# A change to a kernel

A Trainium2 kernel in Tile. Each change is traced through the code before it is run; then its result is given, and at the end why.

## The inputs

From the reference program:

~~~python
kernel_name = 'mk_metaformer_d2_conv_nhwc96_c05b38'
~~~

The reference program's inputs, by name, type and shape:

~~~text
x: float32 [8, 128, 128, 96]
L0_conv_w1: float32 [192, 96]
L0_conv_soa1_scale: float32 [1]
L0_conv_soa1_bias: float32 [1]
L0_conv_cw0: float32 [16, 9, 192, 2]
L0_conv_cw1: float32 [8, 4, 192, 2]
L0_conv_cw2: float32 [24, 13, 192, 2]
L0_conv_sp_w: float32 [48, 96]
L0_conv_bn_gamma: float32 [48]
L0_conv_bn_beta: float32 [48]
L0_conv_bn_mean: float32 [48]
L0_conv_bn_var: float32 [48]
L0_conv_fc1: float32 [36, 144]
L0_conv_mlp_scale: float32 [1]
L0_conv_mlp_bias: float32 [1]
L0_conv_fc2: float32 [576, 36]
L0_conv_w2: float32 [96, 192]
L0_ffn_W1: float32 [384, 96]
L0_ffn_b1: float32 [384]
L0_ffn_W2: float32 [96, 384]
L0_ffn_b2: float32 [96]
L1_conv_w1: float32 [192, 96]
L1_conv_soa1_scale: float32 [1]
L1_conv_soa1_bias: float32 [1]
L1_conv_cw0: float32 [16, 9, 192, 2]
L1_conv_cw1: float32 [8, 4, 192, 2]
L1_conv_cw2: float32 [24, 13, 192, 2]
L1_conv_sp_w: float32 [48, 96]
L1_conv_bn_gamma: float32 [48]
L1_conv_bn_beta: float32 [48]
L1_conv_bn_mean: float32 [48]
L1_conv_bn_var: float32 [48]
L1_conv_fc1: float32 [36, 144]
L1_conv_mlp_scale: float32 [1]
L1_conv_mlp_bias: float32 [1]
L1_conv_fc2: float32 [576, 36]
L1_conv_w2: float32 [96, 192]
L1_ffn_W1: float32 [384, 96]
L1_ffn_b1: float32 [384]
L1_ffn_W2: float32 [96, 384]
L1_ffn_b2: float32 [96]
~~~

## The kernel

This version passes the check below. Parts that the changes do not touch are left out, as marked.

~~~python
from contextlib import ExitStack
import numpy as np
import concourse.bass as bass
import concourse.tile as tile
from concourse import mybir
from concourse._compat import with_exitstack
from concourse.masks import make_identity
F32 = mybir.dt.float32
F16 = mybir.dt.float16
F8 = mybir.dt.float8e5
AF = mybir.ActivationFunctionType
ALU = mybir.AluOpType
AX = mybir.AxisListType
PSUM = bass.MemoryType.PSUM
DRAM = bass.MemoryType.DRAM
B, H, W, C = 8, 128, 128, 96
M = 2 * C
NS = 3
SC = 48
RHID = 36
HID = 4 * C
NKW = W // 2 + 1
HH = H // 2
SCALES = ((16, 9), (8, 4), (24, 13))
NHS = sum(h for h, _ in SCALES)
NWS = sum(w for _, w in SCALES)
NG = 2 * NHS
GP = 112
RG = 8
RH = RG // 2
NRG = H // RG
KC = 4
NKC = NKW // KC
PACK = NKC // 2
GK = 68
UM = 48
UN = 8
NU = NG // UN
NA, NY = 3, 3
LAG = 3
UAHEAD, UPAUSE, UEND = 3, 18, 36
EVENTS_AFTER = ("P", 9)
WE = M + SC
NORM_ACT, NORM_ACT_TAIL = (4, 5, 6, 7), (1, 3, 4, 5, 6, 7)
CAST_ACT, CAST_ACT_TAIL = (0, 1, 2), (0,)
SD_POOL_RAMP = ((0, 1),)
TICK = (
    ("P", 0, 3), ("F", 7, 1), ("S", 6, 0), ("P", 3, 1), ("S", 22, -2), ("S", 2, 1),
    ("S", 23, -2), ("P", 1, 2), ("F", 8, 1), ("S", 3, 1), ("S", 7, 0), ("F", 12, 0),
    ("F", 13, 0), ("S", 8, 0), ("S", 16, -1), ("P", 4, 1), ("P", 12, -1), ("P", 13, -1),
    ("F", 0, 2), ("S", 17, -1), ("F", 14, 0), ("N", 0, 0), ("P", 5, 0), ("S", 9, 0),
    ("F", 9, 1), ("N", 1, 0), ("S", 18, -1), ("F", 15, 0), ("P", 14, -1), ("S", 19, -1),
    ("F", 10, 1), ("S", 0, 3), ("P", 15, -1), ("N", 2, 0), ("P", 16, -1), ("S", 10, 0),
    ("F", 16, 0), ("P", 6, 0), ("S", 11, 0), ("P", 17, -1), ("P", 7, 0), ("S", 12, 0),
    ("S", 4, 1), ("F", 11, 1), ("P", 18, -1), ("P", 8, 0), ("P", 19, -1), ("P", 2, 2),
    ("F", 17, 0), ("P", 20, -1), ("S", 20, -1), ("S", 5, 1), ("F", 18, 0), ("S", 13, 0),
    ("F", 1, 2), ("P", 9, 0), ("S", 21, -1), ("P", 10, 0), ("S", 1, 2), ("F", 2, 2),
    ("F", 3, 2), ("P", 11, 0), ("S", 14, 0), ("S", 15, 0), ("F", 4, 2), ("F", 5, 2),
    ("F", 6, 2),
)
GATE = {
    1: ((19, 0), (30, 1), (41, 2), (50, 3), (55, 4), (58, 5), (63, 6)),
    2: ((3, 7), (19, 8), (27, 9), (35, 10)),
}
RISE = (
    ("F", 7, 1), ("P", 1, 2), ("P", 0, 3), ("P", 13, -1), ("U", 0, 0), ("F", 12, 0),
    ("P", 3, 1), ("P", 5, 0), ("N", 0, 0), ("U", 1, 0), ("P", 4, 1), ("F", 13, 0),
    ("U", 2, 0), ("P", 14, -1), ("P", 6, 0), ("P", 15, -1), ("F", 8, 1), ("P", 16, -1),
    ("P", 17, -1), ("F", 14, 0), ("P", 7, 0), ("P", 18, -1), ("F", 9, 1), ("P", 8, 0),
    ("F", 10, 1), ("P", 19, -1), ("P", 20, -1), ("N", 1, 0), ("F", 15, 0), ("F", 11, 1),
    ("P", 9, 0), ("F", 0, 3), ("P", 10, 0), ("P", 11, 0), ("F", 16, 0), ("F", 1, 2),
    ("F", 2, 2), ("N", 2, 0), ("F", 3, 2), ("F", 17, 0), ("P", 12, 0), ("P", 2, 2),
    ("F", 4, 2), ("F", 5, 2), ("F", 18, 0), ("F", 6, 2),
)
RISE_GATE = {
    1: ((8, 0), (25, 1), (29, 2), (37, 3), (38, 4), (42, 5), (45, 6)),
    2: ((7, 7), (24, 8), (30, 9), (32, 10)),
}
FALL = (
    ("S", 14, -1), ("F", 0, 2), ("S", 6, 0), ("F", 17, -1), ("S", 1, 1), ("S", 19, -2),
    ("S", 0, 2), ("F", 7, 1), ("S", 7, 0), ("F", 18, -1), ("F", 8, 1), ("S", 23, -3),
    ("S", 2, 1), ("S", 15, -1), ("F", 12, 0), ("S", 3, 1), ("N", 0, 0), ("S", 20, -2),
    ("S", 16, -1), ("S", 8, 0), ("S", 21, -2), ("S", 9, 0), ("S", 17, -1), ("S", 10, 0),
    ("S", 18, -1), ("F", 1, 2), ("N", 1, 0), ("F", 9, 1), ("S", 11, 0), ("S", 12, 0),
    ("F", 13, 0), ("F", 10, 1), ("S", 13, 0), ("N", 2, 0), ("F", 14, 0), ("S", 4, 1),
    ("F", 2, 2), ("F", 15, 0), ("S", 5, 1), ("F", 3, 2), ("F", 4, 2), ("F", 16, 0),
    ("S", 22, -2), ("F", 11, 1), ("F", 5, 2), ("F", 6, 2),
)
RAMP = (
    ("U", 0, 0), ("P", 0, 4), ("P", 13, 0), ("U", 1, 0), ("P", 20, -1), ("P", 7, 1),
    ("P", 1, 4), ("U", 2, 0), ("P", 3, 2), ("P", 4, 2), ("P", 8, 1), ("N", 1, -1),
    ("P", 14, 0), ("N", 0, 0), ("N", 2, -1), ("P", 2, 3), ("P", 9, 1), ("P", 10, 1),
    ("P", 15, 0), ("P", 11, 1), ("P", 16, 0), ("P", 17, 0), ("P", 18, 0), ("P", 19, 0),
    ("P", 5, 2), ("P", 12, 1), ("P", 6, 2),
)
TAIL = (
    ("N", 1, -1), ("S", 14, -2), ("S", 20, -3), ("S", 15, -2), ("S", 8, -1), ("S", 21, -3),
    ("S", 0, 2), ("S", 9, -1), ("S", 16, -2), ("S", 17, -2), ("N", 2, -1), ("S", 10, -1),
    ("S", 4, 0), ("S", 5, 0), ("S", 18, -2), ("S", 22, -3), ("S", 1, 1), ("S", 2, 1),
    ("S", 19, -2), ("S", 3, 1), ("S", 11, -1), ("N", 0, 0), ("S", 12, -1), ("S", 6, 0),
    ("S", 7, 0), ("S", 23, -3), ("S", 13, -1),
)
RAMP_BANKS = {
    "pa0": 0, "pa1": 1, "pw0": 2, "pw1": 2, "pt_a": 1, "ps_u": 0, "ps_v0": 3, "ps_v1": 4,
}
BANKS = {
    "ps_g": 4, "ph": 3, "pl": 4, "pa0": 1, "pa1": 0, "pw0": 0, "pw1": 0, "pt_a": 0,
    "pf0": 1, "pf1": 0, "py0": 2, "py1": 2, "pz0": 3, "pz1": 4, "pi0": 3, "pi1": 4,
    "ps_r0": 3, "ps_r1": 4, "pt_c": 1, "pm0": 2, "pm1": 2, "pm2": 0, "po": 1, "px": 3,
    "pg": 3,
}
RISE_BANKS = {
    "ps_g": 3, "ph": 3, "pl": 3, "pa0": 2, "pa1": 0, "pw0": 0, "pw1": 2, "pt_a": 2,
    "pf0": 0, "pf1": 2, "py0": 1, "py1": 1, "pz0": 3, "pz1": 4, "pi0": 3, "pi1": 4,
    "px": 3, "pg": 3, "ps_u": 0, "ps_v0": 3, "ps_v1": 4,
}
FALL_BANKS = {
    "pf0": 0, "pf1": 2, "py0": 1, "py1": 1, "pz0": 3, "pz1": 4, "pi0": 3, "pi1": 4,
    "ps_r0": 3, "ps_r1": 4, "pt_c": 0, "pm0": 1, "pm1": 2, "pm2": 0, "po": 2, "px": 4,
}
TAIL_BANKS = {
    "ps_r0": 3, "ps_r1": 4, "pt_c": 0, "pm0": 0, "pm1": 2, "pm2": 2, "po": 1,
}
LAYER_INS = (
    "conv_w1", "conv_soa1_scale", "conv_soa1_bias", "cw", "conv_sp_w", "conv_bn_gamma",
    "conv_bn_beta", "conv_bn_mean", "conv_bn_var", "conv_fc1", "conv_mlp_scale",
    "conv_mlp_bias", "conv_fc2", "conv_w2", "ffn_W1", "ffn_b1", "ffn_W2", "ffn_b2",
)
def _cubic(t, a=-0.75):
    t = abs(t)
    if t <= 1.0:
        return (a + 2) * t**3 - (a + 3) * t**2 + 1.0
    if t < 2.0:
        return a * t**3 - 5 * a * t**2 + 8 * a * t - 4 * a
    return 0.0
def _resize_mat(old, new):
    m = np.zeros((new, old), np.float32)
    for j in range(new):
        s = j * (old - 1) / (new - 1)
        f = int(np.floor(s))
        for k in range(-1, 3):
            m[j, min(max(f + k, 0), old - 1)] += _cubic(s - (f + k))
    return m
def _constants():
    n = np.arange(128)
# ... lines 146 to 157 left out
    for p in range(2):
        c, s = cos[:HH, p:HH:2].copy(), -sin[:HH, p:HH:2]
        two = np.full((1, HH // 2), 2.0)
        if p == 0:
# ... lines 162 to 185 left out
    for i in range(M // UM):
        rw4[32 * i : 32 * i + NWS] = rw
    made = dict(
        dft=f_w, fwd=np.stack(fwd, 1), inv=np.stack(inv, 1), idft=d, rh=rh2, rw=rw4,
        fwd0=fwd0, inv0=inv0, rh0=rh0.reshape(GP, 128),
    )
    return {k: np.ascontiguousarray(v, dtype=np.float32) for k, v in made.items()}
def _bc(ap, n):
    p, a = ap.shape
    return ap.unsqueeze(2).to_broadcast([p, a, n])
def _bc_mid(ap, n):
    p, a = ap.shape
    return ap.unsqueeze(1).to_broadcast([p, n, a])
@with_exitstack
def metaformer_kernel(ctx: ExitStack, tc: tile.TileContext, x, cst, layers, out):
    nc = tc.nc
    mm = nc.tensor.matmul
    dram = ctx.enter_context(tc.tile_pool(name="dram", bufs=1, space=DRAM))
    const = ctx.enter_context(tc.tile_pool(name="const", bufs=1))
    pp = ctx.enter_context(tc.tile_pool(name="psum", bufs=1, space=PSUM))
    banks = dict(BANKS, ps_w=3)
    on_act, on_pool = {}, {}
    def bank2(name):
        return pp.tile([128, 2, 512], F32, name=name, tag=f"d{banks[name]}")
    def bank1(name):
        return pp.tile([128, 512], F32, name=name, tag=f"s{banks[name]}")
    nc.scalar.preload_act_table_set("natural_log_exp_and_others")
    ident = const.tile([128, 128], F32, name="ident")
    make_identity(nc, ident)
    ident8 = const.tile([128, 128], F8, name="ident8")
    nc.vector.tensor_copy(ident8, ident, saturate=False)
    kt = {}
    def constants(*names):
        for k in names:
            kt[k] = const.tile(list(cst[k].shape), F32, name=f"k_{k}")
            nc.sync.dma_start(kt[k], cst[k])
    ones = const.tile([128, 1], F32, name="ones")
    nc.vector.memset(ones, 1.0)
    mid = [dram.tile([W, H, C], F32, name=f"mid{b}") for b in range(B)]
    u_d = [dram.tile([NKW, GP, M], F32, name=f"u_d{l}") for l in range(len(layers))]
    a_d = [dram.tile([128, HH, 2, M], F32, name=f"a_d{i}") for i in range(NA)]
    y_d = [dram.tile([128, HH, 2, C], F32, name=f"y_d{i}") for i in range(NY)]
    def load_filters(l, p):
        cws[l] = us.tile([128, UM, NG], F32, name="cw")
        for i in range(M // UM):
            nc.sync.dma_start(cws[l][32 * i : 32 * i + NWS], p["cw"][:, i * UM : (i + 1) * UM, :])
    def filters(i):
        l, n0 = i // NU, i % NU * UN
        pu = bank2("ps_u")
        pss = [pu[:NKW, i, : UN * UM] for i in range(2)]
        pss += [bank1(f"ps_v{i}")[:NKW, : UN * UM] for i in range(2)]
        for i in range(M // UM):
            mm(
                pss[i].rearrange("p (n m) -> p n m", m=UM),
                kt["rw"][32 * i : 32 * i + NWS],
                cws[l][32 * i : 32 * i + NWS, :, n0 : n0 + UN].rearrange("p m n -> p n m"),
                start=True,
                stop=True,
            )
        yield
        u = us.tile([NKW, UN, M], F32, name="u", bufs=3)
        uv = u.rearrange("p n (i m) -> p i n m", m=UM)
        for i, ps in enumerate(pss):
            o = ps.rearrange("p (n m) -> p n m", m=UM)
            if i < 2:
                nc.scalar.copy(uv[:, i], o)
            else:
                nc.vector.tensor_copy(uv[:, i], o)
# ... lines 254 to 258 left out
    def padding(l):
        dst = u_d[l][:, NHS:64, :].rearrange("k (a n) m -> k a (n m)", n=4)
        nc.sync.dma_start(dst, _bc_mid(pad, 4))
    K1 = C + 1
    temps = [{}, {}]
    def load(l, name, shape, view):
        temps[l][name] = us.tile(shape, F32, name=name)
        nc.sync.dma_start(temps[l][name], view)
        return temps[l][name]
    def kept(l, name, shape, dtype=F32):
        wts[l][name] = const.tile(shape, dtype, name=f"{name}_{l}")
        return wts[l][name]
    def row(v, n):
        return v.partition_broadcast(n)
    def projection_weights(l, p):
        bva = load(l, "bva", [K1, SC], row(p["conv_bn_var"], K1))
# ... lines 275 to 277 left out
        raw = us.tile([C, WE], F32, name="raw")
# ... lines 279 to 287 left out
        bns = us.tile([K1, SC], F32, name="bns")
        t0 = us.tile([K1, SC], F32, name="bn_t0")
# ... lines 290 to 298 left out
        cen = us.tile([C, C], F32, name="cen")
# ... lines 300 to 312 left out
    def other_weights(l, p):
        wt = wts[l]
        fc1g = load(l, "fc1g", [C, RHID], p["conv_fc1"][:C, :])
        fc1s = us.tile([2 * SC, RHID], F32, name="fc1s")
# ... lines 317 to 376 left out
    xTs = [const.tile([C + 1, RG, 128], F32, name=f"xT{i}") for i in range(2)]
    for t in xTs:
        nc.vector.memset(t[C:], 1.0)
    rwT = const.tile([C, 2, 128], F32, name="rwT")
    nc.vector.memset(rwT, 0.0)
    eps = const.tile([128, 2, RG], F32, name="eps")
    for i, e in enumerate((1e-6, 1e-5)):
        nc.vector.memset(eps[:, i], e)
    ab = ctx.enter_context(tc.tile_pool(name="ab", bufs=2))
    early = ExitStack()
    us = early.enter_context(tc.tile_pool(name="us", bufs=1))
    pad = us.tile([NKW, 4 * M], F32, name="pad")
    nc.gpsimd.memset(pad, 0.0)
    def rows(ap, g, s):
        v = ap.rearrange("(a w) (s h) c -> w a s h c", a=2, s=2)
        return v[:, :, s, g * RH : (g + 1) * RH, :]
    def pixel_rows(ap, g, p, a):
        v = ap.rearrange("(a w) (s h) c -> w a s (h c)", a=2, s=2)
        h = g * RH + 2 * p
        return v[:, a, :, h * C : (h + 2) * C]
    class Norms:
        def __init__(self):
            self.st, self.slots = None, []
        def stats(self, slot, xt):
            if self.st is None:
                self.st = ab.tile([128, 2, RG, 6], F32, name="st")
            for j in range(RG):
                nc.vector.bn_stats(self.st[:, slot, j, :], xt[:, j, :])
            self.slots.append(slot)
            return self
        def steps(self):
            if not self.slots:
                yield from [None] * 3
                return
            sl = slice(min(self.slots), max(self.slots) + 1)
            def new(name):
                return ab.tile([128, 2, RG], F32, name=f"n_{name}")
# ... lines 414 to 417 left out
            sm = ab.tile([128, 2, RG, 2], F32, name="n_sm")
# ... lines 419 to 437 left out
        def __init__(self, l, b):
            self.l, self.b, self.wt = l, b, wts[l]
            self.n = l * B + b
            self.src = x[b] if l == 0 else mid[b]
            self.dst = out[b] if l == len(layers) - 1 else mid[b]
            self.a, self.y = a_d[self.n % NA], y_d[self.n % NY]
    def pixels(jb, g):
        wt = jb.wt
        xt = ab.tile([128, 2, 2, 2 * C], F32, name="xt", bufs=3)
        for p in range(2):
            for a in range(2):
                nc.sync.dma_start(xt[64 * p : 64 * p + 64, a], pixel_rows(jb.src, g, p, a))
        yield
        if g == 0:
            jb.gs = ab.tile([C, NRG], F32, name="gs")
            jb.acc = ab.tile([128, 4, SC], F32, name="acc")
        xt = xt.rearrange("p a s (j c) -> p (a s j) c", c=C)
        nm = norms[-1].stats(0, xt)
        yield
        rs = nm.rs[:, 0]
        xn = ab.tile([128, RG, C], F32, name="xn_a")
        nc.gpsimd.tensor_tensor(xn, xt, _bc(rs, C), ALU.mult)
        yield
        pt = bank2("pt_a").rearrange("p a (r t) -> p (a r) t", t=128)[:C]
        for j in range(RG):
            nc.tensor.transpose(pt[:, j, :], xn[:, j, :], ident)
        yield
        xT = xTs[g % 2]
        nc.scalar.activation(xT[:C], pt, AF.Copy, accum_out=jb.gs[:, g : g + 1])
        yield
        sds = []
        for j in range(2):
            pw = bank2(f"pw{j}")[:, :, : 2 * WE]
            for a in range(2):
                for i in range(2):
                    o = pw[:, a, i * WE : (i + 1) * WE]
                    mm(o, xT[:, 4 * a + 2 * i + j, :], wt["w1"], start=True, stop=True)
            yield
            r = ab.tile([128, 2, 2, WE], F32, name="r")
            nc.scalar.activation(r.rearrange("p a s c -> p a (s c)"), pw, AF.Relu)
            yield
            xs = ab.tile([128, 2, 2, M], F32, name="xs")
            nc.scalar.activation(xs, r[:, :, :, :M], AF.Square)
            yield
            rc = r[:, :, :, M:].rearrange("p a s c -> p (a s) c")
            if g == 0 and j == 0:
                nc.gpsimd.tensor_copy(jb.acc, rc)
            else:
                nc.gpsimd.tensor_tensor(jb.acc, jb.acc, rc, ALU.add)
            yield
            sd = ab.tile([128, 2, 2, M], F32, name="sd")
            for e, op in enumerate((ALU.add, ALU.subtract)):
                on = nc.gpsimd if (j, e) in on_pool["sd"] else nc.vector
                on.tensor_tensor(sd[:, e], xs[:, 0], xs[:, 1], op)
            sds.append(sd)
            yield
        pas = []
        for j, sd in enumerate(sds):
            pa = bank2(f"pa{j}")[:, :, : 2 * M]
            for p in range(2):
                for e in range(2):
                    mm(
                        pa[64 * e : 64 * e + 64, p].rearrange("q (s m) -> q s m", m=M),
                        wt["dft"][64 * p : 64 * p + 64, 64 * e : 64 * e + 64],
                        sd[64 * p : 64 * p + 64, e],
                        start=True,
                        stop=True,
                    )
            pas.append(pa.rearrange("q p (s m) -> q p s m", m=M))
            yield
        at = ab.tile([128, RH, 2, M], F32, name="at")
        av = at.rearrange("q (p j) e m -> q p j e m", j=2)
        for j, pa in enumerate(pas):
            lo = ab.tile([128, 2, M], F32, name="lo")
            nc.scalar.copy(lo, pa[:, :, 1, :])
            yield
            nc.vector.tensor_tensor(av[:, :, j, 0, :], pa[:, :, 0, :], lo, ALU.add)
            nc.vector.tensor_tensor(av[:, :, j, 1, :], pa[:, :, 0, :], lo, ALU.subtract)
            if j == 0:
                yield
        nc.sync.dma_start(jb.a[:, g * RH : (g + 1) * RH], at)
        yield
    def gate(jb):
        wt = jb.wt
        gsum = ab.tile([C, 1], F32, name="gsum", bufs=1)
        nc.vector.tensor_reduce(gsum, jb.gs, AX.X, ALU.add)
        sacc = ab.tile([128, 2, SC], F32, name="sacc", bufs=1)
        nc.vector.tensor_tensor(sacc, jb.acc[:, :2], jb.acc[:, 2:], ALU.add)
        yield
        ps = bank1("ps_g")[: 2 * SC, 0:1]
        mm(ps, sacc.rearrange("p r s -> p (r s)"), ones, start=True, stop=True)
        yield
        ssum = ab.tile([2 * SC, 1], F32, name="ssum", bufs=1)
        nc.vector.tensor_copy(ssum, ps)
        yield
        ph = bank1("ph")[:GK, 0:1]
        mm(ph, wt["fc1g"], gsum, start=True, stop=False)
        mm(ph, wt["fc1s"], ssum, start=False, stop=True)
        yield
        hr = ab.tile([GK, 1], F32, name="hr", bufs=1)
        hm = ab.tile([GK, 1], F32, name="hm", bufs=1)
# ... lines 539 to 542 left out
        pl = bank1("pl")[:C, : 2 * NS]
        for u in range(2):
            for s in range(NS):
                at = s * M + u * C
                mm(
                    pl[:, u * NS + s : u * NS + s + 1], wt["fc2"][:, at : at + C], hm,
                    start=True, stop=True,
                )
        yield
        lv = pl.rearrange("p (u s) -> p u s", s=NS)
        mx = ab.tile([C, 2], F32, name="mx", bufs=1)
        lg = ab.tile([C, 2, NS], F32, name="lg", bufs=1)
# ... lines 555 to 562 left out
        h0 = 0
        for s, (h, _) in enumerate(SCALES):
            to = rwT.rearrange("p u (r h) -> p u r h", r=2)[:, :, :, h0 : h0 + h]
            r, d = (
# ... lines 567 to 570 left out
        yield
        pg = bank1("pg")[:GP, :M]
        for u in range(2):
            nc.tensor.transpose(pg[:, u * C : (u + 1) * C], rwT[:, u, :GP], ident[:C, :C])
        yield
        rw = ab.tile([GP, M], F32, name="rw")
        nc.scalar.copy(rw, pg)
        jb.rw = rw
        yield
    def chunk(k):
        p0, c = (64, k) if k < PACK else (0, k - PACK)
        return k * KC, p0 + c * KC
    def frequencies(jb, k):
        wt = jb.wt
        k0, re = chunk(k)
        im, packed = re + 32, k == PACK
        n = KC + packed
        al = ab.tile([128, 2, KC, M], F32, name="al")
        ut = ab.tile([GP, KC + 1, M], F32, name="ut")
        av = jb.a.rearrange("k h e m -> h e k m")
        for p, first in enumerate((re, im)):
            for e in range(2):
                nc.sync.dma_start(al[64 * p : 64 * p + 64, e], av[:, e, first : first + KC])
        ud = u_d[jb.l].rearrange("k n m -> n k m")
        nc.sync.dma_start(ut[:, 1:], ud[:, k0 : k0 + KC])
        if packed:
            nc.sync.dma_start(ut[:, :1], ud[:, NKW - 1 :])
        yield
        nc.gpsimd.tensor_tensor(ut[:, -n:], ut[:, -n:], _bc_mid(jb.rw, n), ALU.mult)
        if packed:
            nc.vector.tensor_scalar(al[:HH, 0, 0, :], al[:HH, 0, 0, :], wt["dc"], None, ALU.add)
        yield
        alf = al.rearrange("p e k m -> p e (k m)")
        utf = ut.rearrange("p k m -> p (k m)")
        def filter_mm(j):
            pf = bank2(f"pf{j // 2}")
            for t in range(1 if packed and j == 0 else 0, 3):
                c0 = (j + 1) * M + 128 * t
                for i in range(2):
                    mm(
                        pf[:, i, t * 128 : (t + 1) * 128],
                        utf[64 * i : 64 * i + NHS, c0 : c0 + 128],
                        kt["rh"][64 * i : 64 * i + NHS, :],
                        start=True,
                        stop=True,
                    )
            return pf
        def filter_mm_packed():
            px = bank1("px").rearrange("p (t f) -> p t f", t=2)
            for t in range(2):
                pv = px[:, t, :256].rearrange("p (i b k) -> p i b k", b=2, k=HH // 2)
                for b in range(2):
                    c0 = (1 - b) * M + 128 * t
                    mm(
                        pv[:, :, b, :], utf[:, c0 : c0 + 128],
                        kt["rh0"].rearrange("p (i k) -> p i k", k=HH // 2),
                        start=True, stop=True,
                    )
            return px
        def fft_mm(j):
            py = bank2(f"py{j // 2}").rearrange("p a (b e k) -> p (a b) e k", e=2, k=128)
            pack = packed and j == 0
            for t in (0, 2, 1) if pack else range(3):
                c0 = j * M + 128 * t
                for e in range(2):
# ... lines 636 to 638 left out
                        parts = [(0, 64, f0), (64, 128, fe)]
                    for p0, p1, f in parts:
                        mm(py[p0:p1, t, e, :], alf[:, e, c0 + p0 : c0 + p1], f, start=True, stop=True)
            return py.rearrange("p t e (r k) -> p (t e) r k", k=HH)[:, :6]
        def filter_out(pf, px=None):
            cf = ab.tile([128, 2, 3, 128], F32, name="cf")
            pv = pf[:, :, : 3 * 128].rearrange("p r (t f) -> p r t f", f=128)
            if px is None:
                nc.scalar.copy(cf, pv)
                return cf
            xv = px[:, :, :256].rearrange("p t (r f) -> p r t f", f=128)
            nc.scalar.copy(cf[:, :, 0, :], xv[:, :, 0])
            nc.scalar.copy(cf[:64, :, 1, :], xv[:64, :, 1])
            nc.scalar.copy(cf[64:, :, 1, :], pv[64:, :, 1, :])
            nc.scalar.copy(cf[:, :, 2, :], pv[:, :, 2, :])
            return cf
        def products(yv, cf, pack):
            pr = ab.tile([128, 2, 6, 2, HH], F32, name="pr")
            cr, ci = (
                cf[:, i].rearrange("p t f -> p (t f)").rearrange("p (t k) -> p t k", k=HH)
                for i in range(2)
            )
            p0, p1 = pr[:, 0], pr[:, 1]
            crb = cr.unsqueeze(2).to_broadcast([128, 6, 2, HH])
            nc.vector.tensor_tensor(p0, yv, crb, ALU.mult)
            nc.vector.scalar_tensor_tensor(
                p1[:, :, 0, :], yv[:, :, 1, :], -1.0, ci, ALU.mult, ALU.mult
            )
            nc.vector.tensor_tensor(p1[:, :, 1, :], yv[:, :, 0, :], ci, ALU.mult)
            if pack:
                for q, te in ((slice(0, 64), slice(0, 3, 2)), (slice(64, 128), slice(0, 1))):
                    nc.vector.tensor_tensor(
                        p0[q, te, 1, :: HH // 2], yv[q, te, 1, :: HH // 2],
                        ci[q, te, :: HH // 2], ALU.mult,
                    )
            return pr
        def filtered(pr, pack):
            if pack:
                for q, te in ((slice(0, 64), slice(0, 3, 2)), (slice(64, 128), slice(0, 1))):
                    nc.gpsimd.memset(pr[q, 1, te, :, :: HH // 2], 0.0)
            xf = ab.tile([128, 3, 2, 128], F32, name="xf", bufs=3)
            nc.gpsimd.tensor_tensor(
                xf.rearrange("p t e f -> p (t e) f"),
                pr[:, 0].rearrange("p t r k -> p t (r k)"),
                pr[:, 1].rearrange("p t r k -> p t (r k)"),
                ALU.add,
            )
            return xf
        pf0 = filter_mm(0)
        yield
        pf1 = filter_mm(2)
        yield
        px = filter_mm_packed() if packed else None
        yield
        py0 = fft_mm(0)
        yield
        cf0 = filter_out(pf0, px)
        yield
        cf1 = filter_out(pf1)
        yield
        pr0 = products(py0, cf0, packed)
        yield
        xfs = [filtered(pr0, packed)]
        yield
        py1 = fft_mm(2)
        yield
        pr1 = products(py1, cf1, False)
        yield
        xfs.append(filtered(pr1, False))
        yield
        pz = [
            bank1(f"pz{t}")[:, : 4 * C].rearrange("p (j e c) -> p j e c", j=2, e=2)
            for t in range(2)
        ]
        for j, xf in enumerate(xfs):
            for e in range(2):
                for t in range(2):
# ... lines 716 to 729 left out
        zt = ab.tile([128, 2, KC * C], F32, name="zt")
# ... lines 731 to 742 left out
        yo = ab.tile([128, KC * C], F32, name="yo")
        nc.scalar.copy(yo, pi[0][:, : KC * C])
        yield
        yt = ab.tile([128, KC, 2, C], F32, name="yt")
        for s, op in enumerate((ALU.add, ALU.subtract)):
            nc.vector.tensor_tensor(
                yt[:, :, s, :],
# ... lines 750 to 752 left out
            )
        yv = jb.y.rearrange("k h s c -> h k (s c)")
        yi = yt.rearrange("p k s c -> p k (s c)")
        for p, first in enumerate((re, im)):
            nc.sync.dma_start(yv[:, first : first + KC], yi[64 * p : 64 * p + 64])
        yield
    pools = []
    def tokens(jb, g):
        wt = jb.wt
        v = pools[0].tile([128, RH, 2, C], F32, name="v", bufs=3)
        nc.sync.dma_start(v, jb.y[:, g * RH : (g + 1) * RH])
        xr = pools[0].tile([128, 2, RH, C], F32, name="xr", bufs=5)
        for s in range(2):
            nc.sync.dma_start(xr[64 * s : 64 * s + 64], rows(jb.src, g, s))
        yield
        pr = [bank1(f"ps_r{p}")[:, : RH * C] for p in range(2)]
        for p in range(2):
            for s in range(2):
                q = slice(64 * p, 64 * p + 64)
                mm(
                    pr[p][64 * s : 64 * s + 64].rearrange("p (h c) -> p h c", c=C),
                    kt["idft"][q],
                    v[q, :, s, :],
                    start=True,
                    stop=True,
                )
        yield
        xv = xr.rearrange("p a h c -> p a (h c)")
        nc.vector.tensor_tensor(xv, _bc_mid(pr[0], 2), xv, ALU.add)
        for a, op in enumerate((ALU.add, ALU.subtract)):
            nc.vector.tensor_tensor(xv[:, a], xv[:, a], pr[1], op)
        yield
# ... lines 785 to 787 left out
        xn = pools[0].tile([128, RG, C], F8, name="xn_c")
        for h in range(2):
            for j in range(RH * h, RH * h + RH):
                if j in on_act["norm"]:
                    nc.scalar.activation(
                        xn[:, j, :], x8[:, j, :], AF.Identity,
                        bias=nm.nb[:, 1, j : j + 1], scale=nm.rs[:, 1, j : j + 1],
                        saturate=False,
                    )
                else:
                    nc.vector.tensor_scalar(
                        xn[:, j, :], x8[:, j, :], nm.rs[:, 1, j : j + 1], nm.nb[:, 1, j : j + 1],
                        ALU.mult, ALU.add, saturate=False,
                    )
            yield
        pt = bank2("pt_c")[:C]
        for j in range(RG):
            o = pt[:, j // 4, (j % 4) * 128 : (j % 4 + 1) * 128]
            mm(o, xn[:, j, :], ident8, start=True, stop=True)
        yield
        xq = pools[0].tile([C, 2, 512], F8, name="xq")
        nc.scalar.activation(xq, pt, AF.Copy, saturate=False)
        yield
        h8 = pools[0].tile([128, 3, 1024], F8, name="h8")
        for k in range(3):
            pm = bank2(f"pm{k}")
            fk = wt["f1_q"][:, k * 128 : (k + 1) * 128]
            for s in range(2):
                mm(pm[:, s, :], fk, xq[:, s, :], start=True, stop=True)
            yield
            y16 = pools[0].tile([128, 2, 512], F16, name="y16", bufs=3)
            nc.scalar.copy(y16, pm)
            yield
            a16 = pools[0].tile([128, 2, 512], F16, name="a16", bufs=3)
            nc.vector.tensor_scalar(a16, y16, wt["b1"][:, k : k + 1], 0.0, ALU.add, ALU.max)
            yield
            hk = h8[:, k, :].rearrange("p (a b) -> p a b", a=2)
            if k in on_act["cast"]:
                nc.scalar.activation(hk, a16, AF.Copy, saturate=False)
            else:
                nc.gpsimd.tensor_copy(hk, a16, saturate=False)
            yield
        po = bank2("po")
        for j in range(RG):
            for k in range(3):
                mm(
                    po[:, j // 4, (j % 4) * C : (j % 4 + 1) * C],
                    h8[:, k, j * 128 : (j + 1) * 128],
                    wt["f2_q"][:, k, :],
# ... lines 837 to 840 left out
        o16 = pools[0].tile([128, RG, C], F16, name="o16")
        ov, pv = o16.rearrange("p (a b) c -> p a (b c)", a=2), po[:, :, : RH * C]
        if on_act["out"]:
            nc.scalar.copy(ov, pv)
        else:
            nc.vector.tensor_copy(ov, pv)
        yield
        nc.vector.tensor_tensor(o16, o16, _bc_mid(wt["b2"], RG), ALU.add)
        yield
        y = pools[0].tile([128, 2, RH, C], F32, name="y")
        nc.gpsimd.tensor_tensor(y.rearrange("p s h c -> p (s h) c"), x8, o16, ALU.add)
        for s in range(2):
            nc.sync.dma_start(rows(jb.dst, g, s), y[64 * s : 64 * s + 64])
        yield
    stages = {"P": pixels, "F": frequencies, "S": tokens}
    offset = {"P": 0, "F": NRG + LAG, "S": 2 * (NRG + LAG)}
    def group(i):
        i -= UAHEAD
        return min(i, NU - 1) if i < UPAUSE else min(i - UPAUSE + NU, 2 * NU - 1)
    jobs = [Job(l, b) for l in range(len(layers)) for b in range(B)]
    first, behind = max(a for _, _, a in RAMP), -min(a for _, _, a in TAIL)
    at, given, norms = {}, {}, []
    on_act.update(norm=NORM_ACT, cast=CAST_ACT, out=True)
    on_pool.update(sd=SD_POOL_RAMP)
    n = NRG * len(jobs)
    def advance(stage, step, last):
        for i in range(given.get((stage, step), 0), last + 1):
            if (stage, i) not in at:
# ... lines 869 to 874 left out
                else:
                    at[stage, i] = stages[stage](jobs[i // NRG], i % NRG)
            next(at[stage, i])
            given[stage, step] = i + 1
    offset["N"], offset["U"] = -first, 0
    with tc.manual_schedule():
# ... lines 881 to 885 left out
        for t in range(-first, n + offset["S"] + behind + 1):
# ... lines 887 to 900 left out
            if t == UEND:
                padding(1)
                early.close()
                pools.append(ctx.enter_context(tc.tile_pool(name="sb", bufs=2)))
# ... lines 905 to 918 left out
def kernel(**inputs):
# ... lines 920 to 923 left out
    def give(name, a):
        a = np.ascontiguousarray(a)
        arrays[f"in_{name}_dram"] = a
        dt = mybir.dt.from_np(a.dtype)
        return nc.dram_tensor(f"in_{name}_dram", a.shape, dt, kind="ExternalInput").ap()
# ... lines 929 to 946 left out
    out = nc.dram_tensor("out_0_dram", (B, W, H, C), F32, kind="ExternalOutput").ap()
# ... lines 948 to 952 left out
~~~

## The check

Each version is built for the chip and then run in the instruction-level simulator with its race detector on. The run must end, and the outputs must be finite and agree with the reference within bounds. A version can fail by a data race, a semaphore race, a deadlock, NaN or inf, wrong values, a read of memory that it has not written, or a refusal by the build. The simulator fills memory that was never written with NaN and refuses most reads of bytes that still belong to an earlier tile. Tile gives a tile its slot at its first write; tiles of one tag take their slots in the order in which the code first writes them, while other ready work may be reordered; a deadlock over slots is found when the kernel is built.

## Change 1, to the kernel above

~~~diff
--- before.py
+++ after.py
@@ -45,81 +45,86 @@
 CAST_ACT, CAST_ACT_TAIL = (0, 1, 2), (0,)
 SD_POOL_RAMP = ((0, 1),)
 TICK = (
-    ("P", 0, 3), ("F", 7, 1), ("S", 6, 0), ("P", 3, 1), ("S", 22, -2), ("S", 2, 1),
-    ("S", 23, -2), ("P", 1, 2), ("F", 8, 1), ("S", 3, 1), ("S", 7, 0), ("F", 12, 0),
-    ("F", 13, 0), ("S", 8, 0), ("S", 16, -1), ("P", 4, 1), ("P", 12, -1), ("P", 13, -1),
-    ("F", 0, 2), ("S", 17, -1), ("F", 14, 0), ("N", 0, 0), ("P", 5, 0), ("S", 9, 0),
-    ("F", 9, 1), ("N", 1, 0), ("S", 18, -1), ("F", 15, 0), ("P", 14, -1), ("S", 19, -1),
-    ("F", 10, 1), ("S", 0, 3), ("P", 15, -1), ("N", 2, 0), ("P", 16, -1), ("S", 10, 0),
-    ("F", 16, 0), ("P", 6, 0), ("S", 11, 0), ("P", 17, -1), ("P", 7, 0), ("S", 12, 0),
-    ("S", 4, 1), ("F", 11, 1), ("P", 18, -1), ("P", 8, 0), ("P", 19, -1), ("P", 2, 2),
-    ("F", 17, 0), ("P", 20, -1), ("S", 20, -1), ("S", 5, 1), ("F", 18, 0), ("S", 13, 0),
-    ("F", 1, 2), ("P", 9, 0), ("S", 21, -1), ("P", 10, 0), ("S", 1, 2), ("F", 2, 2),
-    ("F", 3, 2), ("P", 11, 0), ("S", 14, 0), ("S", 15, 0), ("F", 4, 2), ("F", 5, 2),
-    ("F", 6, 2),
+    ("P", 0, 3), ("P", 1, 2), ("F", 0, 1), ("F", 1, 1), ("S", 0, 2), ("S", 1, 1),
+    ("S", 2, 1), ("S", 3, 1), ("N", 0, 0), ("N", 1, 0), ("N", 2, 0), ("P", 2, 1),
+    ("P", 3, 0), ("P", 4, 0), ("P", 5, 0), ("P", 6, 0), ("P", 7, 0), ("P", 8, 0),
+    ("P", 9, 0), ("P", 10, 0), ("P", 11, 0), ("P", 12, 0), ("P", 13, 0), ("P", 14, 0),
+    ("P", 15, 0), ("P", 16, 0), ("P", 17, 0), ("P", 18, 0), ("P", 19, 0), ("P", 20, 0),
+    ("F", 2, 0), ("F", 3, 0), ("F", 4, 0), ("F", 5, 0), ("F", 6, 0), ("F", 7, 0),
+    ("F", 8, 0), ("F", 9, 0), ("F", 10, 0), ("F", 11, 0), ("F", 12, 0), ("F", 13, 0),
+    ("F", 14, 0), ("F", 15, 0), ("F", 16, 0), ("F", 17, 0), ("F", 18, 0), ("S", 4, 0),
+    ("S", 5, 0), ("S", 6, 0), ("S", 7, 0), ("S", 8, 0), ("S", 9, 0), ("S", 10, 0),
+    ("S", 11, 0), ("S", 12, 0), ("S", 13, 0), ("S", 14, 0), ("S", 15, 0), ("S", 16, 0),
+    ("S", 17, 0), ("S", 18, 0), ("S", 19, 0), ("S", 20, 0), ("S", 21, 0), ("S", 22, 0),
+    ("S", 23, 0),
 )
 GATE = {
-    1: ((19, 0), (30, 1), (41, 2), (50, 3), (55, 4), (58, 5), (63, 6)),
-    2: ((3, 7), (19, 8), (27, 9), (35, 10)),
+    1: ((0, 0), (0, 1), (0, 2), (0, 3), (0, 4), (0, 5), (0, 6)),
+    2: ((0, 7), (0, 8), (0, 9), (0, 10)),
 }
 RISE = (
-    ("F", 7, 1), ("P", 1, 2), ("P", 0, 3), ("P", 13, -1), ("U", 0, 0), ("F", 12, 0),
-    ("P", 3, 1), ("P", 5, 0), ("N", 0, 0), ("U", 1, 0), ("P", 4, 1), ("F", 13, 0),
-    ("U", 2, 0), ("P", 14, -1), ("P", 6, 0), ("P", 15, -1), ("F", 8, 1), ("P", 16, -1),
-    ("P", 17, -1), ("F", 14, 0), ("P", 7, 0), ("P", 18, -1), ("F", 9, 1), ("P", 8, 0),
-    ("F", 10, 1), ("P", 19, -1), ("P", 20, -1), ("N", 1, 0), ("F", 15, 0), ("F", 11, 1),
-    ("P", 9, 0), ("F", 0, 3), ("P", 10, 0), ("P", 11, 0), ("F", 16, 0), ("F", 1, 2),
-    ("F", 2, 2), ("N", 2, 0), ("F", 3, 2), ("F", 17, 0), ("P", 12, 0), ("P", 2, 2),
-    ("F", 4, 2), ("F", 5, 2), ("F", 18, 0), ("F", 6, 2),
+    ("P", 0, 3), ("P", 1, 2), ("F", 0, 1), ("F", 1, 1), ("N", 0, 0), ("N", 1, 0),
+    ("N", 2, 0), ("P", 2, 1), ("P", 3, 0), ("P", 4, 0), ("P", 5, 0), ("P", 6, 0),
+    ("P", 7, 0), ("P", 8, 0), ("P", 9, 0), ("P", 10, 0), ("P", 11, 0), ("P", 12, 0),
+    ("P", 13, 0), ("P", 14, 0), ("P", 15, 0), ("P", 16, 0), ("P", 17, 0), ("P", 18, 0),
+    ("P", 19, 0), ("P", 20, 0), ("U", 0, 0), ("U", 1, 0), ("U", 2, 0), ("F", 2, 0),
+    ("F", 3, 0), ("F", 4, 0), ("F", 5, 0), ("F", 6, 0), ("F", 7, 0), ("F", 8, 0),
+    ("F", 9, 0), ("F", 10, 0), ("F", 11, 0), ("F", 12, 0), ("F", 13, 0), ("F", 14, 0),
+    ("F", 15, 0), ("F", 16, 0), ("F", 17, 0), ("F", 18, 0),
 )
 RISE_GATE = {
-    1: ((8, 0), (25, 1), (29, 2), (37, 3), (38, 4), (42, 5), (45, 6)),
-    2: ((7, 7), (24, 8), (30, 9), (32, 10)),
+    1: ((0, 0), (0, 1), (0, 2), (0, 3), (0, 4), (0, 5), (0, 6)),
+    2: ((0, 7), (0, 8), (0, 9), (0, 10)),
 }
 FALL = (
-    ("S", 14, -1), ("F", 0, 2), ("S", 6, 0), ("F", 17, -1), ("S", 1, 1), ("S", 19, -2),
-    ("S", 0, 2), ("F", 7, 1), ("S", 7, 0), ("F", 18, -1), ("F", 8, 1), ("S", 23, -3),
-    ("S", 2, 1), ("S", 15, -1), ("F", 12, 0), ("S", 3, 1), ("N", 0, 0), ("S", 20, -2),
-    ("S", 16, -1), ("S", 8, 0), ("S", 21, -2), ("S", 9, 0), ("S", 17, -1), ("S", 10, 0),
-    ("S", 18, -1), ("F", 1, 2), ("N", 1, 0), ("F", 9, 1), ("S", 11, 0), ("S", 12, 0),
-    ("F", 13, 0), ("F", 10, 1), ("S", 13, 0), ("N", 2, 0), ("F", 14, 0), ("S", 4, 1),
-    ("F", 2, 2), ("F", 15, 0), ("S", 5, 1), ("F", 3, 2), ("F", 4, 2), ("F", 16, 0),
-    ("S", 22, -2), ("F", 11, 1), ("F", 5, 2), ("F", 6, 2),
+    ("F", 0, 1), ("F", 1, 1), ("S", 0, 2), ("S", 1, 1), ("S", 2, 1), ("S", 3, 1),
+    ("N", 0, 0), ("N", 1, 0), ("N", 2, 0), ("F", 2, 0), ("F", 3, 0), ("F", 4, 0),
+    ("F", 5, 0), ("F", 6, 0), ("F", 7, 0), ("F", 8, 0), ("F", 9, 0), ("F", 10, 0),
+    ("F", 11, 0), ("F", 12, 0), ("F", 13, 0), ("F", 14, 0), ("F", 15, 0), ("F", 16, 0),
+    ("F", 17, 0), ("F", 18, 0), ("S", 4, 0), ("S", 5, 0), ("S", 6, 0), ("S", 7, 0),
+    ("S", 8, 0), ("S", 9, 0), ("S", 10, 0), ("S", 11, 0), ("S", 12, 0), ("S", 13, 0),
+    ("S", 14, 0), ("S", 15, 0), ("S", 16, 0), ("S", 17, 0), ("S", 18, 0), ("S", 19, 0),
+    ("S", 20, 0), ("S", 21, 0), ("S", 22, 0), ("S", 23, 0),
 )
 RAMP = (
-    ("U", 0, 0), ("P", 0, 4), ("P", 13, 0), ("U", 1, 0), ("P", 20, -1), ("P", 7, 1),
-    ("P", 1, 4), ("U", 2, 0), ("P", 3, 2), ("P", 4, 2), ("P", 8, 1), ("N", 1, -1),
-    ("P", 14, 0), ("N", 0, 0), ("N", 2, -1), ("P", 2, 3), ("P", 9, 1), ("P", 10, 1),
-    ("P", 15, 0), ("P", 11, 1), ("P", 16, 0), ("P", 17, 0), ("P", 18, 0), ("P", 19, 0),
-    ("P", 5, 2), ("P", 12, 1), ("P", 6, 2),
+    ("P", 0, 4), ("P", 1, 4), ("N", 0, 0), ("N", 1, -1), ("N", 2, -1), ("P", 2, 3),
+    ("P", 3, 2), ("P", 4, 2), ("P", 5, 2), ("P", 6, 2), ("P", 7, 2), ("P", 8, 2),
+    ("P", 9, 2), ("P", 10, 2), ("P", 11, 2), ("P", 12, 2), ("P", 13, 2), ("P", 14, 2),
+    ("P", 15, 2), ("P", 16, 2), ("P", 17, 2), ("P", 18, 2), ("P", 19, 2), ("P", 20, 2),
+    ("U", 0, 0), ("U", 1, 0), ("U", 2, 0),
 )
 TAIL = (
-    ("N", 1, -1), ("S", 14, -2), ("S", 20, -3), ("S", 15, -2), ("S", 8, -1), ("S", 21, -3),
-    ("S", 0, 2), ("S", 9, -1), ("S", 16, -2), ("S", 17, -2), ("N", 2, -1), ("S", 10, -1),
-    ("S", 4, 0), ("S", 5, 0), ("S", 18, -2), ("S", 22, -3), ("S", 1, 1), ("S", 2, 1),
-    ("S", 19, -2), ("S", 3, 1), ("S", 11, -1), ("N", 0, 0), ("S", 12, -1), ("S", 6, 0),
-    ("S", 7, 0), ("S", 23, -3), ("S", 13, -1),
+    ("S", 0, 2), ("S", 1, 1), ("S", 2, 1), ("S", 3, 1), ("N", 0, 0), ("N", 1, 0),
+    ("N", 2, 0), ("S", 4, 0), ("S", 5, 0), ("S", 6, 0), ("S", 7, 0), ("S", 8, 0),
+    ("S", 9, 0), ("S", 10, 0), ("S", 11, 0), ("S", 12, 0), ("S", 13, 0), ("S", 14, 0),
+    ("S", 15, 0), ("S", 16, 0), ("S", 17, 0), ("S", 18, 0), ("S", 19, 0), ("S", 20, 0),
+    ("S", 21, 0), ("S", 22, 0), ("S", 23, 0),
 )
 RAMP_BANKS = {
-    "pa0": 0, "pa1": 1, "pw0": 2, "pw1": 2, "pt_a": 1, "ps_u": 0, "ps_v0": 3, "ps_v1": 4,
+    "pa0": 0, "pa1": 1, "pw0a": 2, "pw0b": 3, "pw1a": 2, "pw1b": 3, "pt_aa": 4, "pt_ab": 5,
+    "ps_u": 0, "ps_v0": 2, "ps_v1": 3,
 }
 BANKS = {
-    "ps_g": 4, "ph": 3, "pl": 4, "pa0": 1, "pa1": 0, "pw0": 0, "pw1": 0, "pt_a": 0,
-    "pf0": 1, "pf1": 0, "py0": 2, "py1": 2, "pz0": 3, "pz1": 4, "pi0": 3, "pi1": 4,
-    "ps_r0": 3, "ps_r1": 4, "pt_c": 1, "pm0": 2, "pm1": 2, "pm2": 0, "po": 1, "px": 3,
-    "pg": 3,
+    "ps_g": 3, "ph": 2, "pl": 3, "pa0": 1, "pa1": 0, "pw0a": 2, "pw0b": 3, "pw1a": 2,
+    "pw1b": 3, "pt_aa": 2, "pt_ab": 3, "pf0a": 4, "pf0b": 5, "pf1a": 2, "pf1b": 3, "py0": 0,
+    "py1": 0, "pz0": 4, "pz1": 5, "pi0": 2, "pi1": 3, "ps_r0": 2, "ps_r1": 3, "pt_ca": 4,
+    "pt_cb": 5, "pm0a": 2, "pm0b": 3, "pm1a": 2, "pm1b": 3, "pm2a": 2, "pm2b": 3, "po": 1,
+    "px": 0, "pg": 2,
 }
 RISE_BANKS = {
-    "ps_g": 3, "ph": 3, "pl": 3, "pa0": 2, "pa1": 0, "pw0": 0, "pw1": 2, "pt_a": 2,
-    "pf0": 0, "pf1": 2, "py0": 1, "py1": 1, "pz0": 3, "pz1": 4, "pi0": 3, "pi1": 4,
-    "px": 3, "pg": 3, "ps_u": 0, "ps_v0": 3, "ps_v1": 4,
+    "ps_g": 2, "ph": 2, "pl": 2, "pa0": 0, "pa1": 1, "pw0a": 2, "pw0b": 3, "pw1a": 2,
+    "pw1b": 3, "pt_aa": 2, "pt_ab": 3, "pf0a": 4, "pf0b": 5, "pf1a": 2, "pf1b": 3, "py0": 1,
+    "py1": 1, "pz0": 4, "pz1": 5, "pi0": 2, "pi1": 3, "px": 0, "pg": 2, "ps_u": 0,
+    "ps_v0": 2, "ps_v1": 3,
 }
 FALL_BANKS = {
-    "pf0": 0, "pf1": 2, "py0": 1, "py1": 1, "pz0": 3, "pz1": 4, "pi0": 3, "pi1": 4,
-    "ps_r0": 3, "ps_r1": 4, "pt_c": 0, "pm0": 1, "pm1": 2, "pm2": 0, "po": 2, "px": 4,
+    "pf0a": 4, "pf0b": 5, "pf1a": 2, "pf1b": 3, "py0": 1, "py1": 1, "pz0": 4, "pz1": 5,
+    "pi0": 2, "pi1": 3, "ps_r0": 2, "ps_r1": 3, "pt_ca": 2, "pt_cb": 3, "pm0a": 4, "pm0b": 5,
+    "pm1a": 2, "pm1b": 3, "pm2a": 2, "pm2b": 3, "po": 0, "px": 0,
 }
 TAIL_BANKS = {
-    "ps_r0": 3, "ps_r1": 4, "pt_c": 0, "pm0": 0, "pm1": 2, "pm2": 2, "po": 1,
+    "ps_r0": 2, "ps_r1": 3, "pt_ca": 2, "pt_cb": 3, "pm0a": 2, "pm0b": 3, "pm1a": 2, "pm1b": 3,
+    "pm2a": 2, "pm2b": 3, "po": 1,
 }
 LAYER_INS = (
     "conv_w1", "conv_soa1_scale", "conv_soa1_bias", "cw", "conv_sp_w", "conv_bn_gamma",
@@ -203,12 +208,14 @@
     dram = ctx.enter_context(tc.tile_pool(name="dram", bufs=1, space=DRAM))
     const = ctx.enter_context(tc.tile_pool(name="const", bufs=1))
     pp = ctx.enter_context(tc.tile_pool(name="psum", bufs=1, space=PSUM))
-    banks = dict(BANKS, ps_w=3)
+    banks = dict(BANKS, ps_w=2)
     on_act, on_pool = {}, {}
     def bank2(name):
         return pp.tile([128, 2, 512], F32, name=name, tag=f"d{banks[name]}")
     def bank1(name):
         return pp.tile([128, 512], F32, name=name, tag=f"s{banks[name]}")
+    def halves(name):
+        return [bank1(f"{name}{h}") for h in "ab"]
     nc.scalar.preload_act_table_set("natural_log_exp_and_others")
     ident = const.tile([128, 128], F32, name="ident")
     make_identity(nc, ident)
@@ -449,7 +456,7 @@
                 nc.sync.dma_start(xt[64 * p : 64 * p + 64, a], pixel_rows(jb.src, g, p, a))
         yield
         if g == 0:
-            jb.gs = ab.tile([C, NRG], F32, name="gs")
+            jb.gs = ab.tile([C, 2 * NRG], F32, name="gs")
             jb.acc = ab.tile([128, 4, SC], F32, name="acc")
         xt = xt.rearrange("p a s (j c) -> p (a s j) c", c=C)
         nm = norms[-1].stats(0, xt)
@@ -458,23 +465,28 @@
         xn = ab.tile([128, RG, C], F32, name="xn_a")
         nc.gpsimd.tensor_tensor(xn, xt, _bc(rs, C), ALU.mult)
         yield
-        pt = bank2("pt_a").rearrange("p a (r t) -> p (a r) t", t=128)[:C]
+        pts = [i.rearrange("p (r t) -> p r t", t=128)[:C] for i in halves("pt_a")]
         for j in range(RG):
-            nc.tensor.transpose(pt[:, j, :], xn[:, j, :], ident)
+            nc.tensor.transpose(pts[j // 4][:, j % 4, :], xn[:, j, :], ident)
         yield
         xT = xTs[g % 2]
-        nc.scalar.activation(xT[:C], pt, AF.Copy, accum_out=jb.gs[:, g : g + 1])
+        for a, pt in enumerate(pts):
+            nc.scalar.activation(
+                xT[:C, 4 * a : 4 * a + 4], pt, AF.Copy,
+                accum_out=jb.gs[:, 2 * g + a : 2 * g + a + 1],
+            )
         yield
         sds = []
         for j in range(2):
-            pw = bank2(f"pw{j}")[:, :, : 2 * WE]
-            for a in range(2):
+            pws = [i[:, : 2 * WE] for i in halves(f"pw{j}")]
+            for a, pw in enumerate(pws):
                 for i in range(2):
-                    o = pw[:, a, i * WE : (i + 1) * WE]
+                    o = pw[:, i * WE : (i + 1) * WE]
                     mm(o, xT[:, 4 * a + 2 * i + j, :], wt["w1"], start=True, stop=True)
             yield
             r = ab.tile([128, 2, 2, WE], F32, name="r")
-            nc.scalar.activation(r.rearrange("p a s c -> p a (s c)"), pw, AF.Relu)
+            for a, pw in enumerate(pws):
+                nc.scalar.activation(r[:, a].rearrange("p s c -> p (s c)"), pw, AF.Relu)
             yield
             xs = ab.tile([128, 2, 2, M], F32, name="xs")
             nc.scalar.activation(xs, r[:, :, :, :M], AF.Square)
@@ -603,12 +615,12 @@
         alf = al.rearrange("p e k m -> p e (k m)")
         utf = ut.rearrange("p k m -> p (k m)")
         def filter_mm(j):
-            pf = bank2(f"pf{j // 2}")
+            pf = halves(f"pf{j // 2}")
             for t in range(1 if packed and j == 0 else 0, 3):
                 c0 = (j + 1) * M + 128 * t
                 for i in range(2):
                     mm(
-                        pf[:, i, t * 128 : (t + 1) * 128],
+                        pf[i][:, t * 128 : (t + 1) * 128],
                         utf[64 * i : 64 * i + NHS, c0 : c0 + 128],
                         kt["rh"][64 * i : 64 * i + NHS, :],
                         start=True,
@@ -616,7 +628,7 @@
                     )
             return pf
         def filter_mm_packed():
-            px = bank1("px").rearrange("p (t f) -> p t f", t=2)
+            px = bank2("px")[:, 0, :].rearrange("p (t f) -> p t f", t=2)
             for t in range(2):
                 pv = px[:, t, :256].rearrange("p (i b k) -> p i b k", b=2, k=HH // 2)
                 for b in range(2):
@@ -642,15 +654,17 @@
             return py.rearrange("p t e (r k) -> p (t e) r k", k=HH)[:, :6]
         def filter_out(pf, px=None):
             cf = ab.tile([128, 2, 3, 128], F32, name="cf")
-            pv = pf[:, :, : 3 * 128].rearrange("p r (t f) -> p r t f", f=128)
+            pv = [i[:, : 3 * 128].rearrange("p (t f) -> p t f", f=128) for i in pf]
             if px is None:
-                nc.scalar.copy(cf, pv)
+                for r in range(2):
+                    nc.scalar.copy(cf[:, r], pv[r])
                 return cf
             xv = px[:, :, :256].rearrange("p t (r f) -> p r t f", f=128)
             nc.scalar.copy(cf[:, :, 0, :], xv[:, :, 0])
             nc.scalar.copy(cf[:64, :, 1, :], xv[:64, :, 1])
-            nc.scalar.copy(cf[64:, :, 1, :], pv[64:, :, 1, :])
-            nc.scalar.copy(cf[:, :, 2, :], pv[:, :, 2, :])
+            for r in range(2):
+                nc.scalar.copy(cf[64:, r, 1, :], pv[r][64:, 1, :])
+                nc.scalar.copy(cf[:, r, 2, :], pv[r][:, 2, :])
             return cf
         def products(yv, cf, pack):
             pr = ab.tile([128, 2, 6, 2, HH], F32, name="pr")
@@ -800,23 +814,25 @@
                         ALU.mult, ALU.add, saturate=False,
                     )
             yield
-        pt = bank2("pt_c")[:C]
+        pts = [i[:C] for i in halves("pt_c")]
         for j in range(RG):
-            o = pt[:, j // 4, (j % 4) * 128 : (j % 4 + 1) * 128]
+            o = pts[j // 4][:, (j % 4) * 128 : (j % 4 + 1) * 128]
             mm(o, xn[:, j, :], ident8, start=True, stop=True)
         yield
         xq = pools[0].tile([C, 2, 512], F8, name="xq")
-        nc.scalar.activation(xq, pt, AF.Copy, saturate=False)
+        for a, pt in enumerate(pts):
+            nc.scalar.activation(xq[:, a], pt, AF.Copy, saturate=False)
         yield
         h8 = pools[0].tile([128, 3, 1024], F8, name="h8")
         for k in range(3):
-            pm = bank2(f"pm{k}")
+            pm = halves(f"pm{k}")
             fk = wt["f1_q"][:, k * 128 : (k + 1) * 128]
             for s in range(2):
-                mm(pm[:, s, :], fk, xq[:, s, :], start=True, stop=True)
+                mm(pm[s], fk, xq[:, s, :], start=True, stop=True)
             yield
             y16 = pools[0].tile([128, 2, 512], F16, name="y16", bufs=3)
-            nc.scalar.copy(y16, pm)
+            for s in range(2):
+                nc.scalar.copy(y16[:, s], pm[s])
             yield
             a16 = pools[0].tile([128, 2, 512], F16, name="a16", bufs=3)
             nc.vector.tensor_scalar(a16, y16, wt["b1"][:, k : k + 1], 0.0, ALU.add, ALU.max)
~~~

### Trace

1. The diff, hunk by hunk.
   - `TICK`, `RISE`, `FALL`, `RAMP`, `TAIL`: each stage's steps now run consecutively. Both gate tables move to position 0.
   - Bank maps: formerly d0-d2 and s3-s4, now d0-d1 and s2-s5. `ps_w` goes to s2. `halves(name)` makes two one-bank tiles.
   - `pixels`: `gs` becomes `[C, 2*NRG]`. `pt_a` and `pw` become halves, with two activations each.
   - `frequencies`: `pf` becomes halves, `px` becomes `bank2("px")[:, 0, :]`, and `filter_out` copies per half.
   - `tokens`: `pt_c` and `pm` become halves, with copies per half.

2. PSUM size. A `bank2` tile is 4096 B (two banks) and a `bank1` tile is 2048 B (one). Before: 3*2 + 2 = 8 banks. After: 2*2 + 4 = 8 banks. Every printed `bank2` name (`pa`, `py`, `po`, `px`, `ps_u`) maps to 0 or 1, so no d2 survives. `ps_w` is used in a left-out line. With its old value 3, `bank2` would have added a d3 pair beyond eight banks, so it is a `bank1` name and s2 fits.

3. Do the halves cover everything? Transposes: j = 0..3 go to `pts[0][:, j]`, j = 4..7 to `pts[1][:, j-4]`, 4*128 = 512 columns each. The activations write `xT[:C, 0:4]` and `xT[:C, 4:8]`, the old order. `pw`: two slices of WE = 240 give 480 of 512 columns, all read. `pf[i]`: 384 columns. `pm[s]`: 512 columns. Each matmul stays in one bank, and ScalarE may read PSUM, as the Trainium skill's PSUM page states.

4. Is every column of `gs` written? For g = 0 the columns are 0, 1; for g = 7, 14, 15; for g = 15, 30, 31. `tensor_reduce(gsum, jb.gs, AX.X, ALU.add)` sums all 32, giving the same total. Closed.

5. Packed chunk in `filter_out`: j = 0 starts at t = 1, so columns 0:128 of each `pf` half stay unwritten. The copies read `pv[r][64:, 1, :]` and `pv[r][:, 2, :]`, both written, while t = 0 and the lower half of t = 1 come from `px`. `px` holds 2*256 = 512 columns of one bank, all written by the two t and two b values. No NaN here.

6. Schedule lags. P0 runs 3 ahead and P2 1 ahead: `xt` holds groups t+1, t+2, t+3 at most, against `bufs=3`. S0 runs 2 ahead and S22 0 ahead: `xr` holds three, against five. N2 precedes the next tick's P2, and S4 and S5 use the previous tick's statistics, so two `rs` slots serve.

7. Does F start before its inputs exist? F has offset 19. F0 of chunk 0 runs at t = 18, P20 of group 15 at t = 13. `a_d` has three buffers: job 3's first write comes at t = 48, while F0 of job 0's chunk 15 is at t = 33. S has offset 38, S0 of group 0 is at t = 36 and F18 of chunk 15 at t = 34. The gate dispatch is left out, but moving F1 from 2 ahead to 1 ahead and the gate earlier in the tick widens that margin. P13 now ends in its own tick, before the next tick's gate.

8. Does the run reach the end? `behind` becomes 0. The last t is n + 38, and S23 of group n-1 needs n + 37. Closed.

9. Slots in P and S, with `bufs=1` per tag. s2/s3: `pt_a` is written at P3 and read at P4; `pw0` P5/P6; `pw1` P10/P11; `ps_r` S1/S2; `pm` S8/S9, S12/S13, S16/S17. Each read precedes the next writer in the tick. d1 and d0: `pa0` and `pa1` are written at P15, P16 and read through P20. `po` uses d1 after that. Clear.

10. Slots in F: `pf0` s4/s5 is written at F2 and read at F6; `pf1` s2/s3 F3/F7; `pz` s4/s5 starts after F12. `py1` d0 is written at F10 and read at F11. `py0` d0 is written at F5 and read at F8.

11. What about `px`? `BANKS` has `"px": 0`, `"py0": 0`, and both use `bank2`, so both have tag d0. `yield`s put `filter_mm_packed()` at F4, `fft_mm(0)` at F5 and `filter_out(pf0, px)` at F6. `TICK` lists ("F", 4, 0), ("F", 5, 0), ("F", 6, 0). At chunk k = 8, `px` takes the only d0 slot at F4. `py0` needs it for its first write at F5, yet the last reads of `px`, the `xv` copies into `cf`, are written only at F6.

12. Do the other phases share this? `RISE_BANKS` has px 0 and py0 1; `FALL_BANKS` has px 0 and py0 1. Both keep them apart. Job 0's chunk 8 runs at t = 27, before `UEND` = 36, apparently under RISE. Job 1's chunk 8, index 24, runs at t = 43, under `TICK` as far as the printed lines show. The old map had px on s3 and py0 on d2.

13. Could reordering rescue it? The `cf` copies are ScalarE work that needs `pf0` and `px`, not `py0`. There is no data cycle, and a scheduler free to take them first would release d0. The body, however, runs under `with tc.manual_schedule():`. If that holds the written order, the F5 matmul asks for a slot whose release depends on work not yet placed, and the build finds no way forward. In the old `TICK`, d1 for example has no such overlap: it holds `pf0` F2 to F6, then `pt_c` S6 to S7. The Trainium skill does not say how a manual schedule behaves.

14. Could it be a race or wrong values instead? `px` and `py0` are separate tiles of one tag, so slot release is tracked and no silent overwrite follows.

15. Weighing. The splits, sums, lags and bank total hold. The one fault found is d0 asked for at F5 while `px` still awaits its F6 readers in the packed chunk under `BANKS`. If written order binds, a slot deadlock at build is the forecast; if ready ScalarE work may pass, the kernel should pass.

Verdict before the run: it deadlocks (chance of passing: 33 in 100).

### Result

The version passed the check.

## Why change 1 passed

A near version deadlocked:

~~~text
DeadlockException: Deadlock detected!
Tile pf1a_3995 (needed by I-3997, InstMatmult from kernel.py::622) is waiting for a slot of tag 's2' of pool 'psum' (bufs=1); all of that tag's slots are held by pf0a_3989.
If the tiles on a line above must be live at the same time, raise bufs= for their tag or give some of them another tag.
  line 964, in kernel: with tile.TileContext(nc) as tc:
~~~

From that version to this one:

~~~diff
--- before.py
+++ after.py
@@ -113,11 +113,11 @@
 }
 RISE_BANKS = {
-    "ps_g": 2, "ph": 2, "pl": 2, "pa0": 0, "pa1": 0, "pw0a": 2, "pw0b": 3, "pw1a": 2,
-    "pw1b": 3, "pt_aa": 2, "pt_ab": 3, "pf0a": 2, "pf0b": 3, "pf1a": 2, "pf1b": 3, "py0": 1,
+    "ps_g": 2, "ph": 2, "pl": 2, "pa0": 0, "pa1": 1, "pw0a": 2, "pw0b": 3, "pw1a": 2,
+    "pw1b": 3, "pt_aa": 2, "pt_ab": 3, "pf0a": 4, "pf0b": 5, "pf1a": 2, "pf1b": 3, "py0": 1,
     "py1": 1, "pz0": 4, "pz1": 5, "pi0": 2, "pi1": 3, "px": 0, "pg": 2, "ps_u": 0,
     "ps_v0": 2, "ps_v1": 3,
 }
 FALL_BANKS = {
-    "pf0a": 2, "pf0b": 3, "pf1a": 2, "pf1b": 3, "py0": 1, "py1": 1, "pz0": 4, "pz1": 5,
+    "pf0a": 4, "pf0b": 5, "pf1a": 2, "pf1b": 3, "py0": 1, "py1": 1, "pz0": 4, "pz1": 5,
     "pi0": 2, "pi1": 3, "ps_r0": 2, "ps_r1": 3, "pt_ca": 2, "pt_cb": 3, "pm0a": 4, "pm0b": 5,
     "pm1a": 2, "pm1b": 3, "pm2a": 2, "pm2b": 3, "po": 0, "px": 0,
~~~

The packed chunk (`k == PACK`, 8) is the tight place. Under `BANKS`, `px` and `py0` share d0: `px` is written at F4, `py0` at F5, and the `px` readers are written at F6. The wait is safe. The `px` matmuls precede those of `py0` on TensorE, and the two `xv` copies need only `px` and come first in `filter_out`. ScalarE can release d0 while TensorE waits.

The near version gave `pf0a` and `pf1a` tag s2 in `RISE_BANKS` and `FALL_BANKS`. The diff also moves `pa1` from 0 to 1 in `RISE_BANKS`, a tag the message does not name. Its ids leave exactly four between `pf0b` (3990, by inference) and `pf1a_3995`. That fits the four matmuls of the packed `filter_mm(0)`; an ordinary chunk issues six. There `pf1` waits for `pf0a`, whose copies stand behind the `px` copies on ScalarE, and the `px` matmuls stand behind `pf1` on TensorE. That closes a cycle. Earlier unpacked chunks, with no `px` copy in front, likely got past the same sharing.

`"pf0a": 4, "pf0b": 5` beside `"pf1a": 2, "pf1b": 3` removes the cycle. The rule, inferred from code and message, is that under `tc.manual_schedule()` each engine likely keeps its written order while different engines may overtake each other. Under that order, a shared slot of a tag with `bufs=1` deadlocks if its release depends on the waiter or on work queued behind the waiter.

On a chip. No chip run of this version is shown, and a pass in the simulator leaves that open.

The trace in hindsight. Step 13 went wrong. It saw that the `cf` copies need `pf0` and `px`, "not `py0`", and found no data cycle. It then let `with tc.manual_schedule():` mean one written order across all engines, without support.

Tracing each engine's queue would have pointed to a pass. TensorE has `pf0`, `pf1`, `px`, `py0`; ScalarE has the `xv` copies first. Nothing ScalarE needs for releasing d0 lies behind the `py0` matmul. Step 11 is right that the `px` readers are written after F5, but the order between two engines' instructions is not a dependency. Step 15 carried the unsupported reading into the forecast.

Step 10 lists `pf0` on s4/s5 and `pf1` on s2/s3 but does not note that this separation is essential in the packed chunk, where `px` sits between the filter matmuls and the first `pf0` read. Step 1 overstates when it says that each stage's steps run consecutively: in `TICK`, P0 and P1, F0 and F1, and S0 to S3 stand at the head, apart from the rest of their stages. Step 6 names S22 for `xr`, but by the yields its last reader, the final add into `y`, is S23; both are 0 ahead, so the count of three stands. The ticks in step 12 hold on recount.

To carry over. When a change remaps PSUM tags with `bufs=1`, follow each engine's queue separately in the special-case iteration. Ask whether the copies that free the slot, or anything ahead of them on their engine, need work queued behind the waiting matmul.
